# A change to a kernel

A Trainium2 kernel in raw Bass. Each change is traced through the code before it is run; then its result is given, and at the end why.

## The inputs

The reference program's inputs, by name, type and shape:

~~~text
L0_attn_hidden_states: float32 [2, 512, 256]
L0_attn_Wq: float32 [256, 256]
L0_attn_Wk: float32 [256, 64]
L0_attn_Wv: float32 [256, 64]
L0_attn_Wo: float32 [256, 256]
L0_ffn_w_gate_up: float32 [2048, 256]
L0_ffn_w_down: float32 [256, 1024]
L1_attn_W_in: float32 [768, 256]
L1_attn_b_in: float32 [768]
L1_attn_W_out: float32 [256, 256]
L1_attn_b_out: float32 [256]
L1_ffn_router_w: float32 [256, 8]
L1_ffn_gate_w: float32 [8, 256, 512]
L1_ffn_up_w: float32 [8, 256, 512]
L1_ffn_down_w: float32 [8, 512, 256]
~~~

## The kernel

This version passes the check below. Parts that the changes do not touch are left out, as marked.

~~~python
from contextlib import ExitStack
import numpy as np
import concourse.bass as bass
from concourse import mybir
ALU = mybir.AluOpType
ACT = mybir.ActivationFunctionType
F32 = mybir.dt.float32
BF16 = mybir.dt.bfloat16
F32R = mybir.dt.float32r
I32 = mybir.dt.int32
AX = mybir.AxisListType.X
P = 128
B, S, D = 2, 512, 256
TOK = B * S
NT = TOK // P
TB = S // P
KD = D // P
HEADS, KVH, HD = 16, 4, 16
GR = HEADS // KVH
QKH = HEADS + KVH
INTER = 1024
NI = INTER // P
E, EI = 8, 512
# ... lines 24 to 30 left out
ROWS_WARM, TILE_WARM = 4, 8
# ... lines 32 to 37 left out
FIRST_EXPERTS = 3
EMPTYINGS = 4
SURE = TOK // P
VW = 32
QK_AT = 8192 + 2048 + NI * S
WGU_AT = 4096
LN_EPS = 1e-5
UNITS = B * KVH
STEPS = UNITS * TB
# ... lines 47 to 60 left out
        lo, w = cols[name]
# ... lines 62 to 96 left out
    PE = {"prob": .22, "score": .22, "values": .9, "stack_T": .45, "gate": .65, "up": .65, "down": .43, "heads_norm": .43, "max_rows": .22,
          "attn_T": .43, "wo": 1.7, "wo_half": 1.7, "rows_T": .43, "logits": 3.4, "counts": .4}
# ... lines 99 to 104 left out
        kind = item[0]
# ... lines 106 to 113 left out
        if kind in ("gate", "up", "down"):
# ... lines 115 to 120 left out
        if kind in ("stack_T", "attn_T", "wo", "rows_T", "logits", "counts"):
# ... lines 122 to 125 left out
    def other(self, engine, time, what, since=0.):
# ... lines 127 to 129 left out
        kind = item[0]
        if kind in self.PE:
# ... lines 132 to 155 left out
        elif kind in ("heads_norm", "wo"):
            self.other("dve", {"heads_norm": .8, "wo": 1.3}[kind], ("misc",), t)
        elif kind in ("stack_T", "attn_T", "rows_T", "logits"):
# ... lines 159 to 163 left out
        elif kind in ("slots", "norm_sums", "norm_root"):
            self.other("dve", {"slots": .55, "norm_sums": 1.2, "norm_root": .7}[kind], (kind,))
def attention_plan():
# ... lines 167 to 175 left out
    after = {}
# ... lines 177 to 187 left out
    for step, h, stage in ((17, 2, ("attn_T", 0, 0)), (18, 0, ("attn_T", 0, 1)), (18, 2, ("wo", 0, 0)), (19, 1, ("wo", 0, 1)),
                           (19, 0, ("norm_sums", 0, 0)), (19, 3, ("norm_sums", 0, 1)), (20, 0, ("norm_root", 0, 0)),
                           (20, 1, ("norm_root", 0, 1)), (20, 2, ("norm_root", 0, 2)), (20, 3, ("norm_root", 0, 3)),
                           (21, 0, ("norm_apply", 0)),
                           (21, 2, ("rows_T", 0, 0)), (22, 0, ("rows_T", 0, 1)), (22, 2, ("logits", 0)),
                           (23, 1, ("route", 0, 0)), (23, 3, ("route", 0, 1)), (24, 1, ("route", 0, 2)), (24, 3, ("counts", 0)),
                           (24, 3, ("place", 0))):
        due(step, h, stage)
    last = B - 1
    due(STEPS - 4, 3, ("attn_T", last, 0))
# ... lines 198 to 206 stand in the diff
        f = fill.pop(0)
# ... lines 208 to 225 left out
        elif m in (5, 8, 10, 11, 12, 14):
# ... lines 227 to 241 left out
    for n in range(STEPS):
# ... lines 243 to 247 left out
        for hh in range(GR):
            pace = start + (total - start) * (GR * n + hh + 1) / (GR * STEPS)
            items = [("prob", n, hh)]
# ... lines 251 to 262 left out
        emit()
# ... lines 264 to 272 stand in the diff
    plan = attention_plan()
# ... lines 274 to 276 left out
    with ExitStack() as ctx:
        def sb(name, shape, dt=F32):
            return ctx.enter_context(nc.sbuf_tensor(name, shape, dt))
# ... lines 280 to 288 left out
        xnT, x_low_words = two_views("xnT", [P, KD, TOK], [(KD * TOK, F32R)])
        gx = sb("gx", [P, NT, D])
        Wm, _, x_high1, _ = two_views("experts", [P, E * EW], [(QK_AT, F32), (KD * S, F32R), (E * EW - QK_AT - KD * S, F32)])
        Sa, _, w_low_words, _ = two_views("shared", [P, 10240], [(WGU_AT, F32), (2 * KD * INTER, F32R), (10240 - WGU_AT - 2 * KD * INTER, F32)])
# ... lines 293 to 296 left out
        bin_b = late[:, 8 * D:11 * D]
        bout_b = late[:, 11 * D:12 * D]
        router = sb("router", [P, KD, E])
# ... lines 300 to 307 left out
        st1 = sb("st1", [P, 6, NT])
        small = sb("small", [P, 3, 80])
# ... lines 310 to 312 left out
        rsum = sb("rsum", [P, 16])
        nmax = sb("nmax", [P, 16])
# ... lines 315 to 320 stand in the diff
            a = i % XR
# ... lines 322 to 324 left out
        def const(name):
            lo, w = cols[name]
            return cst[:, lo:lo + w]
        PAIRS = (TB + 1) * E
        onehot = ranks[:, TB * E:2 * TB * E]
        def earlier(level, back=0):
            at_ = ((TB - 1) * E, 2 * TB * E + 2 * E, 2 * TB * E + 2 * E + PAIRS)[level] - back * E
            return ranks[:, at_:at_ + PAIRS]
        ident = const("ident")
        wqkv = wl0[:, 0:768].rearrange("p (k n) -> p k n", k=KD)
        wo = wl0[:, 768:1280].rearrange("p (k n) -> p k n", k=KD)
# ... lines 336 to 357 left out
        qkv1 = (stack_words[:, 0:TB * 3 * D].rearrange("p (j n) -> p j n", j=TB), Sa[:, 0:TB * 3 * D].rearrange("p (j n) -> p j n", j=TB))
        kv = Sa[:, 6144:8192].rearrange("p (j n) -> p j n", j=NT)
        rope_t = Sa[:, 4096:6144]
        yg = Sa[:, 0:2048].rearrange("p (j n) -> p j n", j=NT)
        ya = Sa[:, 4096:6144].rearrange("p (j n) -> p j n", j=NT)
        hmT = Sa[:, 8192:9216].rearrange("p (a n) -> p a n", a=2)
# ... lines 364 to 369 stand in the diff
            if (k, lo // INTER) == (KD - 1, 1):
                return w_high_rest[:, lo - INTER:hi - INTER]
# ... lines 372 to 379 left out
        ps = ctx.enter_context(nc.psum_tensor("ps", [P, 8, 512], F32))
# ... lines 381 to 387 stand in the diff
                 "max_done misc_free mparts_ready mrow_psum norm_ready onehot out_ready parts_done parts_in pool_step "
                 "prob_ready product_done product_ready qT_psum qT_ready qk_copied qkv1_copied qkv1_psum qkv1_ready "
# ... lines 390 to 397 left out
        exp_loaded = [sem(f"expert{e}_in") for e in range(E)]
        x_sem = [sem(f"slot_rows_loaded{a}") for a in range(XR)]
        result_sem = [sem(f"results_loaded{q}") for q in range(NT // 2)]
        out_sem = [sem(f"out_stored{q}") for q in range(NT // 2)]
        block = ctx.enter_context(nc.Block())
        def score_at(m):
            u, r = divmod(m, 16)
            return u // KVH, u % KVH, r // TB, r % TB
# ... lines 406 to 413 stand in the diff
                continue
# ... lines 415 to 425 left out
        def place(it):
            if it in end_bank:
# ... lines 428 to 437 stand in the diff
        def stack_copy(n):
# ... lines 439 to 507 left out
        def key_norms(b, eng, ops, chain):
            eng.wait_ge(s["ksum_sq"], b + 1)
            chain(ops.tensor_scalar_max(st1[:, 0, TB * b:TB * b + TB], st1[:, 3, TB * b:TB * b + TB], 1e-24))
            for stage in range(4):
                inverse_root(TB * b, TB * b + TB, stage, ops, chain)
        @block.sync
        def _(sp):
# ... lines 515 to 537 left out
            def expert_here(e):
                sp.wait_ge(exp_loaded[e], 16)
                sp.sem_inc(s["experts_here"], 1)
# ... lines 541 to 543 left out
            sp.wait_ge(s["wo_ready"], B * TB // 2)
            for e in range(E):
                if e == late_expert:
                    sp.wait_ge(s["qT_psum"], KD)
                    sp.wait_ge(s["ksum_sq"], 1)
                    sp.wait_ge(s["kv_ready"], 1)
                sp.dma_start(Wm[:, e * EW:(e + 1) * EW], experts_in[e]).then_inc(exp_loaded[e], 16)
                if e == FIRST_EXPERTS - 1:
                    sp.wait_ge(s["tile_experts"], 1)
                    sp.wait_ge(s["scattered"], 16 * NT)
                    for i in range(XR):
# ... lines 555 to 562 stand in the diff
                if i + XR < MT:
# ... lines 564 to 579 left out
        def _(pool):
# ... lines 581 to 588 left out
            def lower_weights(piece):
                k, lo = weight_pieces[piece]
# ... lines 591 to 593 left out
            def lower_rows(b):
                for k in range(KD):
# ... lines 596 to 598 left out
                    nc.gpsimd.tensor_tensor(x_low(b, k), xk, x_high(b, k).bitcast(F32), ALU.subtract).then_inc(s["x_low_ready"], 1)
# ... lines 600 to 607 left out
            for stage in range(4):
                if stage == 2:
# ... lines 610 to 619 stand in the diff
                pool.wait_ge(s["rows_norm"], NT + TB * (b + 1))
                for j in range(TB * b, TB * b + TB):
                    nc.gpsimd.indirect_dma_start(
# ... lines 623 to 637 stand in the diff
                    out=y_dram[:, :], out_offset=bass.IndirectOffsetOnAxis(ap=slot_row(i, TOKEN_COL, TOKEN_COL + 1).bitcast(I32), axis=0),
                    in_=ysb[:, i % 2, :], in_offset=None, bounds_check=TOK - 1, oob_is_err=False).then_inc(y_store[i % 2], 16)
            def all_stored(n):
                for a in range(2):
                    pool.wait_ge(y_store[a], 16 * ((n + 1 - a) // 2))
# ... lines 643 to 648 stand in the diff
                pool.wait_ge(result_sem[q], 16)
                pool.wait_ge(s["branch_ready"], NT // 2)
# ... lines 651 to 653 left out
        def _(act):
            steps = [0]
            def chain(ins):
# ... lines 657 to 666 stand in the diff
            nc.scalar.activation(identb[:], ident, ACT.Copy).then_inc(s["identb_ready"], 1)
            for k in range(KD):
                act.wait_ge(s["xnT_psum"], k + 1)
                nc.scalar.activation(xnT[:, k, 0:S], ps[:, k, :], ACT.Copy).then_inc(s["xnT_ready"], 1)
            def projections(b):
                lo = 4 - 4 * b
                act.wait_ge(s["qkv_psum"], TB * (b + 1))
                for c in range(2):
                    nc.scalar.activation(qk[:, TB * b + 2 * c:TB * b + 2 * c + 2, :], ps[:, lo + 2 * c:lo + 2 * c + 2, 0:QKH * HD],
                                         ACT.Copy).then_inc(s["qk_copied"], 1)
# ... lines 677 to 679 left out
            def round_weights(piece):
                k, lo = weight_pieces[piece]
# ... lines 682 to 691 left out
            for k in range(KD):
                act.wait_ge(s["xnT_psum"], KD + k + 1)
                nc.scalar.activation(xnT[:, k, S:2 * S], ps[:, KD + k, :], ACT.Copy).then_inc(s["xnT_ready"], 1)
# ... lines 695 to 697 left out
            for to in (3, 4):
                nc.scalar.activation(place_in_stack(to, 0, HEADS), place_in_stack(0, 0, HEADS), ACT.Copy).then_inc(s["slots_copied"], 1)
            projections(1)
            def key_squares(b):
                for j in range(TB * b, TB * b + TB):
# ... lines 703 to 715 stand in the diff
                elif kind == "prob":
                    _, n, hh = it
                    act.wait_ge(s["prob_ready"], 4 * n + hh + 1)
                    if n >= 2 and hh == 0:
                        act.wait_ge(s["values_done"], n - 1)
                    nc.scalar.activation(probs[:, n % 2, hh, :], ps[:, 2 + hh % 2, :], ACT.Exp,
                                         scale=float(HD) ** -0.5).then_inc(s["exp_done"], 1)
                elif kind == "stack_T":
                    _, b, c = it
                    n = stack_order.index(c) if b == 0 else 10 + c
                    if b or n not in (1, 2):
                        src, dst = stacked(b, c, n)
                        act.wait_ge(s["stack_T"], n + 1)
# ... lines 729 to 735 stand in the diff
                    act.wait_ge(s["rows_T"], KD * b + k + 1)
                    nc.scalar.activation(xnT[:, k, S * b:S * b + S], bank, ACT.Copy).then_inc(read, 1)
                elif kind == "logits":
# ... lines 739 to 744 stand in the diff
                    act.wait_ge(s["gate_ready"], c + 1)
# ... lines 746 to 748 left out
                    nc.scalar.activation(tanh_g[:, c % 2, :], ps[:, bank_use[("gate", c)][0], :], ACT.Tanh, scale=0.5).then_inc(s["tanh_done"], 1)
                elif kind == "down" and it[2] == NI - 1:
                    j = it[1]
                    act.wait_ge(s["down_ready"], j + 1)
                    act.wait_ge(s["up_free"], bank_use[("up", NI * (j // TB) + NI - 1)][1] + 1)
# ... lines 754 to 763 left out
                elif kind == "attn_T":
# ... lines 765 to 768 left out
                    bank, read, _ = place(it)
# ... lines 770 to 789 left out
            def tile(i):
                act.wait_ge(s["e_gate"], i + 1)
                if i >= 2:
                    act.wait_ge(s["e_h"], i - 1)
                nc.scalar.activation(tanh_g[:, i % 2, :], ps[:, i % 2, :], ACT.Tanh, scale=0.5).then_inc(s["e_tanh"], 1)
                if i:
                    hmT_copy(i - 1)
                if i + 1 < MT:
                    xsT_copy(i + 1)
                if i:
                    result_tanh(i - 1)
# ... lines 801 to 813 stand in the diff
                        q_copy(n)
            n_tiles = act.value_load(tiles_n[0:1, 0:1], min_val=SURE, max_val=MT)
            tiles_from(act, n_tiles, SURE, tile, rest)
        @block.vector
        def _(dve):
# ... lines 819 to 823 left out
            def norm_sums(j0, j1):
# ... lines 825 to 830 left out
            def norm_root(b, stage):
                j0, j1 = TB * b, TB * b + TB
                if stage == 0:
                    chain(nc.vector.tensor_scalar_add(st1[:, 0, j0:j1], mv[:, j0:j1, 1], LN_EPS))
                inverse_root(j0, j1, stage, nc.vector, chain)
# ... lines 836 to 844 stand in the diff
                dve.wait_ge(x_in_s[b], 16)
                norm_sums(TB * b, TB * b + TB)
# ... lines 847 to 849 left out
            def lower_weights(piece):
                k, lo = weight_pieces[piece]
                dve.wait_ge(s["w_high_ready"], piece + 1)
                w = wgu[:, k, lo:lo + INTER]
                nc.vector.tensor_tensor(w_low(k, lo, lo + INTER), w, w_high(k, lo, lo + INTER).bitcast(F32), ALU.subtract).then_inc(s["w_low_ready"], 1)
# ... lines 855 to 860 left out
            def qkv1_bias(j):
                dve.wait_ge(s["qkv1_psum"], j + 1)
                if j == 0:
                    dve.wait_ge(s["stack_T"], 10 * B)
                nc.vector.tensor_tensor(qkv1[j // TB][:, j % TB, :], qkv1_bank(j).rearrange("p a n -> p (a n)")[:, 0:3 * D], bin_b, ALU.add
                                        ).then_inc(s["qkv1_ready"], 1)
            def rope1(b, part):
                r2 = qkv1[b][:, :, 0:2 * D].rearrange("p j (q n) -> p j q n", q=2)
                rot = r2[:, :, :, 0:ROT]
                pair = rot.rearrange("p j q (r two) -> p j q r two", two=2)
                n_ = TB * 2 * ROT
                ta = rope_t[:, 0:n_].rearrange("p (j q n) -> p j q n", j=TB, q=2)
                tb = rope_t[:, n_:2 * n_].rearrange("p (j q n) -> p j q n", j=TB, q=2)
                tbp = tb.rearrange("p j q (r two) -> p j q r two", two=2)
                half = [P, TB, 2, ROT // 2]
                angle = lambda name, shape: const(name).rearrange("p (j o n) -> p j o n", j=TB, o=1).to_broadcast(shape)
                if part:
                    nc.vector.tensor_tensor(rot, ta, tb, ALU.add).then_inc(s["rope_q"], 1)
# ... lines 879 to 885 stand in the diff
                chain(nc.vector.tensor_tensor(tbp[:, :, :, :, 1], pair[:, :, :, :, 0], angle("sin1o", half), ALU.mult))
            region1 = small[:, 2, 40:48]
# ... lines 888 to 891 left out
            def route(b, stage):
                lg = small[:, 0, 32 * b:32 * b + 32]
                l3 = lg.rearrange("p (j e) -> p j e", j=TB)
                best = small[:, 0, 64:64 + TB].rearrange("p (j o) -> p j o", o=1)
# ... lines 896 to 902 stand in the diff
                    chain(nc.vector.tensor_tensor(l3, l3, prob.to_broadcast([P, TB, E]), ALU.is_ge))
                elif stage == 1:
# ... lines 905 to 929 left out
            for it in plan:
# ... lines 931 to 939 left out
                elif kind == "stack_T" and it[1] == 0:
                    n = stack_order.index(it[2])
                    if n in (1, 2):
                        src, dst = stacked(0, it[2], n)
                        dve.wait_ge(s["stack_T"], n + 1)
                        nc.vector.tensor_copy(dst, src.rearrange("p (h s) -> p h s", h=2)).then_inc(s["stack_copied2"], 1)
                elif kind == "slots":
                    to, of = it[1:]
                    dve.wait_ge(s["parts_in"], B)
                    nc.vector.tensor_copy(place_in_stack(to, 0, HEADS), place_in_stack(of, 0, HEADS)).then_inc(s["slots_copied"], 1)
                elif kind == "norm_sums":
                    _, b, c = it
                    dve.wait_ge(s["x1_part"], TB // 2 * b + c + 1)
                    norm_sums(TB * b + 2 * c, TB * b + 2 * c + 2)
# ... lines 954 to 960 stand in the diff
# ... lines 961 to 967 left out
                    nc.vector.tensor_tensor(mparts[:, :, 2, :], r0, mparts[:, :, 1, :], ALU.subtract).then_inc(s["mparts_ready"], 1)
# ... lines 969 to 1001 left out
                    nc.vector.tensor_copy(oTs, ps[:, 4, :]).then_inc(s["heads_copied"], 1)
# ... lines 1003 to 1013 left out
                elif kind == "wo":
# ... lines 1015 to 1023 left out
                    bank, read, value = place(it)
# ... lines 1025 to 1034 stand in the diff
                    route(it[1], it[2])
                elif kind == "place":
                    row_tails(it[1])
                    place_rows(it[1], misc, s["misc_free"])
                elif kind == "routing_start":
# ... lines 1040 to 1046 stand in the diff
            b3 = big.rearrange("p (e k) -> p e k", e=E)
# ... lines 1048 to 1067 left out
            nc.vector.tensor_scalar_min(tile_e[:], tr, float(E - 1))
            chain(nc.vector.tensor_reduce(column(at_row), rows, AX, ALU.add))
# ... lines 1070 to 1078 stand in the diff
                    ins = nc.vector.scalar_tensor_tensor(kv[:, j0, :], kv[:, j, :], st1[:, 4, j:j + 1], kv[:, j0, :], ALU.mult, ALU.add)
                    if j < j0 + TB - 1:
                        chain(ins)
# ... lines 1082 to 1088 stand in the diff
            def branch(c):
                two = lambda a: a[:, 2 * c:2 * c + 2, 0:D]
                bank = ps[:, 7, :].rearrange("p (j n) -> p j n", j=2)
                dve.wait_ge(s["branch_psum"], c + 1)
                nc.vector.tensor_tensor(two(gx), bank, bout_b.rearrange("p (o n) -> p o n", o=1).to_broadcast([P, 2, D]), ALU.add
# ... lines 1094 to 1104 stand in the diff
                    dve.wait_ge(y_store[k % 2], 16 * (k // 2))
                nc.vector.tensor_scalar_mul(ysb[:, k % 2, :], ps[:, 6, 0:D], slot_row(k, PROB_COL, PROB_COL + 1)).then_inc(s["y_half"], 1)
                dve.wait_ge(s["y_tanh"], k + 1)
                nc.vector.scalar_tensor_tensor(ysb[:, k % 2, :], ytanh, 1.0, ysb[:, k % 2, :], ALU.add, ALU.mult).then_inc(s["y_ready"], 1)
            def tile(i):
                dve.wait_ge(s["e_tanh"], i + 1)
                if i >= 2:
                    dve.wait_ge(s["hm_T"], i - 1)
                nc.vector.scalar_tensor_tensor(gated[:, i % 2, :], tanh_g[:, i % 2, :], 1.0, ps[:, i % 2, :], ALU.add, ALU.mult
                                               ).then_inc(s["e_gated"], 1)
                dve.wait_ge(s["e_gated"], i + 1)
                dve.wait_ge(s["e_up"], i + 1)
                nc.vector.tensor_tensor(hm[:, i % 2, :], gated[:, i % 2, :], ps[:, 2 + i % 2, :], ALU.mult).then_inc(s["e_h"], 1)
                if i:
# ... lines 1119 to 1130 stand in the diff
                    elif kind == "branch":
                        branch(n)
            n_tiles = dve.value_load(tiles_n[0:1, 0:1], min_val=SURE, max_val=MT)
            tiles_from(dve, n_tiles, SURE, tile, lambda i: result(i - 1))
            def total(q):
                if q == NT // 2 - 1:
# ... lines 1137 to 1150 left out
        def _(pe):
            def keep_warm(n, bank):
                for _ in range(n):
                    nc.tensor.transpose(ps[:, bank, 0:P], ident, ident)
# ... lines 1155 to 1180 left out
            def wo_product(b, c, a, k, bank):
                at_ = P * (2 * c + a)
                return nc.tensor.matmul(bank[:, D * a:D * a + D], anT[:, k, at_:at_ + P], wo[:, k, :],
                                        start=k == 0 and a == 0, stop=k == KD - 1 and a == 1)
            def qkv(j, part):
                bank = qkv1_bank(j)
                if part:
                    pass
                elif j == 0:
                    pe.wait_ge(s["layer1_loaded"], 64)
                    for bk in (6, 7):
# ... lines 1192 to 1202 stand in the diff
                if part == 2:
                    last.then_inc(s["qkv1_psum"], 1)
            def counts(b, bank):
                pe.wait_ge(s["onehot"], b + 1)
                nc.tensor.matmul(bank[:, 0:PAIRS], const("ones"), earlier(2), start=True, stop=False)
                nc.tensor.matmul(bank[:, 0:TB * E], const("before"), onehot, start=False, stop=True).then_inc(s["counts"], 1)
            for it in plan:
# ... lines 1210 to 1213 left out
                elif kind == "stack_T":
# ... lines 1215 to 1227 left out
                    for a in range(2):
                        for t in range(TB):
                            at_ = (a * TB + t) * P
                            last = nc.tensor.transpose(src[:, at_:at_ + P], stack[:, QKH * t + 2 * c + a, :], identb[:])
                    last.then_inc(s["stack_T"], 1)
                elif kind == "rows_T":
                    _, b, k = it
                    bank = place(it)[0]
# ... lines 1236 to 1239 left out
                    last.then_inc(s["rows_T"], 1)
                elif kind == "logits":
# ... lines 1242 to 1244 left out
                    bank = place(it)[0]
                    if bank is misc:
                        pe.wait_ge(*place(("rows_T", b, KD - 1))[1:])
                    for k in range(KD):
# ... lines 1249 to 1256 stand in the diff
                    b, g, hh, t = score_at(m)
# ... lines 1258 to 1263 left out
                    if m == 16 * KVH:
                        pe.wait_ge(s["misc_free"], misc_use[("stack_T", 1, 9)] + 1)
# ... lines 1266 to 1308 left out
                elif kind == "attn_T":
                    _, b, k = it
                    bank = place(it)[0]
# ... lines 1312 to 1368 left out
                        ins.then_inc(s["down_ready"], 1)
# ... lines 1370 to 1379 stand in the diff
                    pe.wait_ge(s["xsT_ready"], i)
                for k in range(KD):
                    last = nc.tensor.transpose(ps[:, 4, P * k:P * k + P], slot_row(i, P * k, P * k + P), ident)
                last.then_inc(s["xs_T"], 1)
# ... lines 1384 to 1390 left out
            def down(i):
                pe.wait_ge(s["hmT_ready"], i + 1)
# ... lines 1393 to 1399 stand in the diff
                last.then_inc(s["e_down"], 1)
            base = {}
            def tile(i):
                chosen = pe.value_load(tile_e[0:1, i:i + 1], min_val=0, max_val=E - 1)
                pe.wait_ge(s["experts_here"], chosen + 1)
                base[i] = chosen * EW
                pe.wait_ge(s["xsT_ready"], i + 1)
                if i >= 2:
                    pe.wait_ge(s["e_gated"], i - 1)
                for k in range(KD):
                    last = nc.tensor.matmul(ps[:, i % 2, :], xsT[:, i % 2, P * k:P * k + P], Wm[:, bass.ds(base[i] + EI * k, EI)],
                                            start=k == 0, stop=k == KD - 1)
                last.then_inc(s["e_gate"], 1)
                if i:
# ... lines 1414 to 1419 stand in the diff
                last.then_inc(s["e_up"], 1)
                if i + 1 < MT:
                    rows_T(i + 1)
                if i:
                    down(i - 1)
            def q_T(n):
                b, k = divmod(n, KD)
                pe.wait_ge(s["rope_q"], b + 1)
                if n == B * KD - 1:
                    pe.wait_ge(s["qT_ready"], n)
                for t in range(TB):
# ... lines 1431 to 1443 stand in the diff
                pe.wait_ge(s["wsc_ready"], KD * (2 * c // TB + 1))
# ... lines 1445 to 1474 stand in the diff
                down(i - 1)
# ... lines 1476 to 1507 left out
~~~

## The check

Each version is built for the chip and then run in the instruction-level simulator with its race detector on. The run must end, and the outputs must be finite and agree with the reference within bounds. A version can fail by a data race, a semaphore race, a deadlock, NaN or inf, wrong values, a read of memory that it has not written, or a refusal by the build. The simulator fills memory that was never written with NaN and refuses most reads of bytes that still belong to an earlier tile.

## Change 1, to the kernel above

~~~diff
--- before.py
+++ after.py
@@ -198,9 +198,9 @@
     due(STEPS - 3, 3, ("wo_half", last))
     qkv1 = [("qkv1", j, part) for j in range(TB) for part in range(3)]
     end = [("heads_out", UNITS - 1), qkv1[0], ("heads_norm", UNITS - 1), qkv1[1], ("routing_start",), ("attn_T", last, 1), qkv1[2],
-           ("wo", last, 0), ("norm_sums", last, 0), ("wo", last, 1), ("norm_sums", last, 1),
-           *[("norm_root", last, stage) for stage in range(4)], ("norm_apply", last), *qkv1[3:],
-           ("rows_T", last, 0), ("rows_T", last, 1), ("rope1", 0, 0), ("logits", last)]
+           ("qkv1_out", 0), ("wo", last, 0), ("norm_sums", last, 0), ("wo", last, 1), ("norm_sums", last, 1), qkv1[3], ("raw_T", 0),
+           *qkv1[4:6], ("raw_T", 1), ("qkv1_out", 1), qkv1[6], ("raw_logits",), *[("norm_root", last, stage) for stage in range(4)],
+           ("norm_apply", last), *qkv1[7:9], ("qkv1_out", 2), qkv1[9], ("rows_T", last, 0), ("rows_T", last, 1)]
     plan = []
     def emit():
         nonlocal spent
@@ -264,9 +264,11 @@
     plan += [("values", STEPS - 1)] + end
     assert not after
     return plan
-def side_work(i):
-    return {0: [("squares", 1), ("sum_tiles", 0), ("q_T", 2), ("q_T", 3), ("sum", 0)], 1: [("norm", 1), ("branch", 0)],
-            2: [("branch", 1), ("sum", 1)], 3: [("branch", 2)], 4: [("branch", 3)]}.get(i, [])
+PE_BETWEEN = {2: [("q_T", 3)], 3: [("branch", 0)], 4: [("branch", 1)], 5: [("branch", 2)], 6: [("branch", 3)]}
+PE_AFTER = {1: [("q_T", 2)], 2: [("sum", 0)], 4: [("sum", 1)]}
+DVE_AFTER = {0: [("rope", 1), ("product", 1)], 1: [("sum_tiles", 0)], 2: [("sum", 0)], 3: [("branch", 0), ("sum_tiles", 1)],
+             4: [("branch", 1), ("sum", 1)], 5: [("branch", 2)], 6: [("branch", 3)]}
+ACT_AFTER = {1: [("q_T", 2), ("squares", 1)], 2: [("q_T", 3)]}
 def two_gated_blocks(nc, x_in, wqkv_in, wo_in, wgu_in, wdn_in, win_in, bin_in, wout_in, bout_in,
                      router_in, experts_in, const_in, empty_in, out):
     cols, cwidth = const_columns()
@@ -315,6 +317,7 @@
         nres = sb("nres", [P, 2, 16])
         mparts = sb("mparts", [P, TB, SPLIT, GR], BF16)
         acol = sb("acol", [P, 4])
+        router_c = sb("router_c", [P, KD, E])
         tile_r = sb("tile_r", [P, MT], I32)
         ranks = sb("ranks", [P, 160])
         def slot_row(i, lo=0, hi=RW):
@@ -364,6 +367,7 @@
         wsc = Sa[:, 3072:4096].rearrange("p (b k n) -> p b k n", b=B, k=KD)
         ysb = bin_b[:, 0:2 * D].rearrange("p (a n) -> p a n", a=2)
         ytanh = bin_b[:, 2 * D:3 * D]
+        rawT = Sa[:, 2048:3072].rearrange("p (c k n) -> p c k n", c=2, k=KD)
         squares = wl0[:, 1024:1280]
         hm = wl0[:, 0:1024].rearrange("p (a n) -> p a n", a=2)
         def w_high(k, lo, hi):
@@ -381,7 +385,7 @@
         misc = ps[:, 5, :]
         miscb = misc.bitcast(BF16)
         x_in_s = [sem(f"x_loaded{b}") for b in range(B)]
-        names = ("acol_psum acol_ready act_step attn_T_ready bias_added branch_free branch_psum branch_ready "
+        names = ("raw_T raw_ready router_mean router_centred logits_scaled gates_ready acol_psum acol_ready act_step attn_T_ready bias_added branch_free branch_psum branch_ready "
                  "const_loaded cos1 counts down_ready down_tanh dve_step e_down e_gate e_gated e_h e_tanh e_up "
                  "early_gate_free early_up_free end_free exp_done experts_here first_part gate_free gate_ready heads_T "
                  "heads_copied hmT_ready hm_T identb_ready ksum_sq kv_ready kv_summed late_loaded layer1_loaded logits "
@@ -406,8 +410,7 @@
         bank_use = {}
         uses = {2: 0, 3: 0, 6: 0, 7: 0}
         misc_use = {}
-        end_bank = {("attn_T", B - 1, 1): 2, ("wo", B - 1, 0): 0, ("wo", B - 1, 1): 1, ("rows_T", B - 1, 0): 0, ("rows_T", B - 1, 1): 1,
-                    ("logits", B - 1): 2}
+        end_bank = {("attn_T", B - 1, 1): 2, ("wo", B - 1, 0): 0, ("wo", B - 1, 1): 1, ("rows_T", B - 1, 0): 0, ("rows_T", B - 1, 1): 1}
         end_use = {it: n for n, it in enumerate(end_bank)}
         for it in plan:
             if it in end_bank:
@@ -428,10 +431,10 @@
                 return ps[:, end_bank[it], :], s["end_free"], end_use[it] + 1
             return misc, s["misc_free"], misc_use[it] + 1
         q_bank = (0, 1, 7, 7)
-        def biased(j):
-            return j + 1 if j < 1 else j
+        def qkv1_evacuated(j):
+            return (s["qkv1_copied"], j) if 1 <= j < TB else (s["qkv1_ready"], max(j - TB + 2, 1))
         def qkv1_bank(j):
-            lo = 6 if j % 2 == 0 else 3
+            lo = 6 if j % 2 == 0 else 2
             return ps[:, lo:lo + 2, :]
         free_sem = {2: s["early_gate_free"], 3: s["early_up_free"], 6: s["gate_free"], 7: s["up_free"]}
         stack_order = list(STACK_ORDER)
@@ -555,8 +558,9 @@
                         if i == 3:
                             sp.wait_ge(s["qkv1_psum"], NT)
                         load_rows(i)
-                    for a in range(FIRST_EXPERTS):
-                        expert_here(a)
+                        if i == 0:
+                            for a in range(FIRST_EXPERTS):
+                                expert_here(a)
             for e in range(FIRST_EXPERTS, E):
                 expert_here(e)
             def reload_rows(i):
@@ -610,10 +614,9 @@
                     pool.wait_ge(s["mparts_ready"], 1)
                 prepare(1, stage, pool, nc.gpsimd, chain)
             lower_rows(1)
-            def key_times_value(b):
-                pool.wait_ge(s["rope_q"], b + 1)
-                nc.gpsimd.tensor_tensor(kv[:, TB * b:TB * b + TB, :], qkv1[b][:, :, D:2 * D], qkv1[b][:, :, 2 * D:3 * D], ALU.mult
-                                        ).then_inc(s["kv_ready"], 1)
+            pool.wait_ge(s["router_mean"], 1)
+            nc.gpsimd.tensor_tensor(router_c[:], router[:], small[:, 1, 0:E].rearrange("p (o e) -> p o e", o=1).to_broadcast([P, KD, E]),
+                                    ALU.subtract).then_inc(s["router_centred"], 1)
             def scatter(b):
                 pool.wait_ge(s["slots"], b + 1)
                 pool.wait_ge(s["slots_emptied"], 16 * EMPTYINGS)
@@ -623,15 +626,9 @@
                         out=xs_dram[:, :], out_offset=bass.IndirectOffsetOnAxis(ap=smi[:, j:j + 1], axis=0),
                         in_=xn[:, j, :], in_offset=None).then_inc(s["scattered"], 16)
             scatter(0)
-            pool.wait_ge(s["qkv1_copied"], 1)
-            pool.wait_ge(s["layer1_loaded"], 64)
-            nc.gpsimd.tensor_tensor(qkv1[0][:, 1, :], qkv1[0][:, 1, :], bin_b, ALU.add).then_inc(s["bias_added"], 1)
-            pool.wait_ge(s["bias_added"], 1)
             scatter(1)
-            key_times_value(0)
             key_norms(0, pool, nc.gpsimd, chain)
             pool.sem_inc(s["norm_ready"], 1)
-            key_times_value(1)
             def store(i):
                 pool.wait_ge(s["y_ready"], i + 1)
                 nc.gpsimd.indirect_dma_start(
@@ -643,6 +640,9 @@
                 pool.sem_inc(s["results_stored"], 1)
             for i in range(SURE):
                 store(i)
+                if i == 0:
+                    key_norms(1, pool, nc.gpsimd, chain)
+                    pool.sem_inc(s["norm_ready"], 1)
             n_tiles = pool.value_load(tiles_n[0:1, 0:1], min_val=SURE, max_val=MT)
             tiles_from(pool, n_tiles, SURE, store, all_stored)
             for q in range(NT // 2 - 1, NT // 2):
@@ -657,10 +657,9 @@
                 steps[0] += 1
                 ins.then_inc(s["act_step"], 1)
                 act.wait_ge(s["act_step"], steps[0])
-            def apply_norm(b):
+            def apply_norm(b, lo, hi):
                 act.wait_ge(s["std_ready"], B + b + 1)
-                act.wait_ge(s["up_ready"], NI)
-                for j in range(TB * b, TB * b + TB):
+                for j in range(TB * b + lo, TB * b + hi):
                     nc.scalar.activation(xn[:, j, 0:D], x[:, j, :], ACT.Identity, scale=st1[:, 4, j:j + 1], bias=st1[:, 5, j:j + 1]
                                          ).then_inc(s["rows_norm"], 1)
             act.wait_ge(s["const_loaded"], 16)
@@ -703,13 +702,21 @@
                     act.wait_ge(s["rope_q"], b + 1)
                     chain(nc.scalar.activation(squares, qkv1[b][:, j % TB, D:2 * D], ACT.Square, accum_out=st1[:, 2, j:j + 1]))
                 nc.scalar.activation(st1[:, 3, TB * b:TB * b + TB], st1[:, 2, TB * b:TB * b + TB], ACT.Copy).then_inc(s["ksum_sq"], 1)
+            def qkv1_out(j):
+                act.wait_ge(s["qkv1_psum"], j + 1)
+                act.wait_ge(s["stack_T"], 10 * B)
+                nc.scalar.activation(qkv1[0][:, j, :], qkv1_bank(j).rearrange("p a n -> p (a n)")[:, 0:3 * D], ACT.Copy
+                                     ).then_inc(s["qkv1_copied"], 1)
             for it in plan:
                 kind = it[0]
-                if kind == "qkv1" and it[1:] == (1, 2):
-                    act.wait_ge(s["qkv1_psum"], 2)
-                    act.wait_ge(s["stack_T"], 10 * B)
-                    nc.scalar.activation(qkv1[0][:, 1, :], qkv1_bank(1).rearrange("p a n -> p (a n)")[:, 0:3 * D], ACT.Copy
-                                         ).then_inc(s["qkv1_copied"], 1)
+                if kind == "qkv1_out" and it[1]:
+                    qkv1_out(it[1])
+                elif kind == "raw_T":
+                    c = it[1]
+                    act.wait_ge(s["raw_T"], c + 1)
+                    act.wait_ge(s["values_done"], STEPS)
+                    nc.scalar.activation(rawT[:, c, :, :], ps[:, (5, 1)[c], :].rearrange("p (k n) -> p k n", k=KD), ACT.Copy
+                                         ).then_inc(s["raw_ready"], 1)
                 elif kind == "round":
                     act.wait_ge(s["parts_done"], 1)
                     round_rows(*it[1:])
@@ -729,7 +736,13 @@
                         nc.scalar.activation(dst, src.rearrange("p (h s) -> p h s", h=2), ACT.Copy
                                              ).then_inc(s["misc_free" if b else "stack_copied"], 1)
                 elif kind == "norm_apply" and it[1] < B - 1:
-                    apply_norm(it[1])
+                    act.wait_ge(s["up_ready"], NI)
+                    apply_norm(it[1], 0, TB)
+                elif kind == "norm_apply":
+                    act.wait_ge(s["logits_scaled"], 1)
+                    nc.scalar.activation(small[:, 0, 32:64], small[:, 0, 32:64], ACT.Exp, scale=-1.0).then_inc(s["gates_ready"], 1)
+                    act.wait_ge(s["up_ready"], B * NI)
+                    apply_norm(it[1], TB // 2, TB)
                 elif kind == "rows_T":
                     _, b, k = it
                     bank, read, _ = place(it)
@@ -739,6 +752,7 @@
                     b = it[1]
                     bank, read, _ = place(it)
                     act.wait_ge(s["logits"], b + 1)
+                    nc.scalar.activation(small[:, 1, 0:E], bank[:, 32:32 + E], ACT.Copy, scale=1.0 / D).then_inc(s["router_mean"], 1)
                     nc.scalar.activation(small[:, 0, 32 * b:32 * b + 32], bank[:, 0:32], ACT.Exp, scale=-1.0).then_inc(read, 1)
                 elif kind == "gate" and it[2] == KD - 1:
                     c = it[1]
@@ -801,13 +815,14 @@
             def rest(i):
                 hmT_copy(i - 1)
                 result_tanh(i - 1)
+            qkv1_out(3)
             key_squares(0)
             for n in range(KD):
                 q_copy(n)
             xsT_copy(0)
             for i in range(SURE):
                 tile(i)
-                for kind, n in side_work(i):
+                for kind, n in ACT_AFTER.get(i, ()):
                     if kind == "squares":
                         key_squares(n)
                     elif kind == "q_T":
@@ -836,9 +851,9 @@
                 if stage == 3:
                     nc.vector.scalar_tensor_tensor(st1[:, 5, j0:j1], mv[:, j0:j1, 0], -1.0, st1[:, 4, j0:j1], ALU.mult, ALU.mult
                                                    ).then_inc(s["std_ready"], 1)
-            def apply_norm(layer, b):
+            def apply_norm(layer, b, n=TB):
                 dve.wait_ge(s["std_ready"], B * layer + b + 1)
-                for j in range(TB * b, TB * b + TB):
+                for j in range(TB * b, TB * b + n):
                     nc.vector.tensor_scalar(xn[:, j, 0:D], x[:, j, :], st1[:, 4, j:j + 1], st1[:, 5, j:j + 1], ALU.mult, ALU.add
                                             ).then_inc(s["rows_norm"], 1)
             for b in range(B):
@@ -879,7 +894,7 @@
                     return
                 if b:
                     dve.wait_ge(s["rope_q"], b)
-                dve.wait_ge(s["qkv1_ready"], biased(TB * b + TB - 1))
+                dve.wait_ge(*qkv1_evacuated(TB * b if b == 0 else NT - 1))
                 dve.wait_ge(s["bias_added"], 1)
                 nc.vector.tensor_tensor(ta, rot, angle("cos1", [P, TB, 2, ROT]), ALU.mult)
                 nc.vector.tensor_tensor(tbp[:, :, :, :, 0], pair[:, :, :, :, 1], angle("sin1e", half), ALU.mult)
@@ -896,7 +911,10 @@
                 prob = xn[:, TB * b:TB * b + TB, PROB_COL:PROB_COL + 1]
                 desc = const("desc").rearrange("p (o e) -> p o e", o=1).to_broadcast([P, TB, E])
                 if stage == 0:
-                    dve.wait_ge(*place(("logits", b))[1:])
+                    if b == 0:
+                        dve.wait_ge(*place(("logits", b))[1:])
+                    else:
+                        dve.wait_ge(s["gates_ready"], 1)
                     chain(nc.vector.tensor_scalar_add(lg, lg, 1.0))
                     chain(nc.vector.reciprocal(lg, lg))
                     chain(nc.vector.tensor_reduce(prob, l3, AX, ALU.max))
@@ -954,7 +972,12 @@
                 elif kind == "norm_root":
                     norm_root(it[1], it[2])
                 elif kind == "norm_apply" and it[1] == B - 1:
-                    apply_norm(1, it[1])
+                    dve.wait_ge(s["std_ready"], 2 * B)
+                    dve.wait_ge(s["logits"], B)
+                    nc.vector.tensor_tensor(small[:, 0, 32:64].rearrange("p (j e) -> p j e", j=TB), ps[:, 5, 0:32].rearrange("p (j e) -> p j e", j=TB),
+                                            st1[:, 4, TB:NT].rearrange("p (j o) -> p j o", o=1).to_broadcast([P, TB, E]), ALU.mult
+                                            ).then_inc(s["logits_scaled"], 1)
+                    apply_norm(1, it[1], TB // 2)
                 elif kind == "max_parts":
                     u = it[1]
                     dve.wait_ge(s["max_done"], 16 * (u + 1))
@@ -1025,10 +1048,8 @@
                     nc.vector.tensor_tensor(t, t, bank, ALU.mult).then_inc(read, 1)
                     dve.wait_ge(read, value)
                     nc.vector.scalar_tensor_tensor(xx, t, 0.25, xx, ALU.mult, ALU.add).then_inc(s["x1_part"], 1)
-                elif kind == "qkv1" and it[2] == 2 and it[1] != 1:
-                    qkv1_bias(it[1])
-                elif kind == "rope1":
-                    rope1(it[1], it[2])
+                elif kind == "qkv1_out" and it[1] == 0:
+                    qkv1_bias(0)
                 elif kind == "route":
                     if it[2] == 0:
                         dve.wait_ge(s["late_loaded"], 32)
@@ -1040,7 +1061,6 @@
                     row_tails(B - 1)
             for stage in range(3):
                 route(B - 1, stage)
-            rope1(0, 1)
             place_rows(B - 1, ps[:, 5, :], None)
             tot = small[:, 2, 0:E]
             big = small[:, 0, 0:E * NT]
@@ -1070,9 +1090,13 @@
             chain(nc.vector.tensor_tensor(at_row, at_row, const("tile_row"), ALU.add))
             nc.vector.tensor_copy(tiles_n[:], end[:, E - 1:E])
             nc.vector.tensor_scalar_min(tile_r[:], at_row, float(SLOTS - P)).then_inc(s["tile_experts"], 1)
-            qkv1_bias(TB)
+            def product(b):
+                dve.wait_ge(s["rope_q"], b + 1)
+                nc.vector.tensor_tensor(kv[:, TB * b:TB * b + TB, :], qkv1[b][:, :, D:2 * D], qkv1[b][:, :, 2 * D:3 * D], ALU.mult
+                                        ).then_inc(s["kv_ready"], 1)
             def sum_tiles(b):
                 dve.wait_ge(s["kv_ready"], b + 1)
+                dve.wait_ge(s["norm_ready"], b + 1)
                 j0 = TB * b
                 chain(nc.vector.tensor_scalar_mul(kv[:, j0, :], kv[:, j0, :], st1[:, 4, j0:j0 + 1]))
                 for j in range(j0 + 1, j0 + TB):
@@ -1082,7 +1106,7 @@
                 ins.then_inc(s["kv_summed"], 1)
             def scaled_output(b):
                 dve.wait_ge(s["acol_psum"], b + 1)
-                nc.vector.tensor_copy(acol[:, KD * b:KD * b + KD], ps[:, 7, 0:KD]).then_inc(s["acol_ready"], 1)
+                nc.vector.tensor_copy(acol[:, KD * b:KD * b + KD], ps[:, 6, D:D + KD]).then_inc(s["acol_ready"], 1)
                 dve.wait_ge(s["acol_ready"], b + 1)
                 for k in range(KD):
                     nc.vector.tensor_scalar_mul(wsc[:, b, k, :], wout[:, k, :], acol[:, KD * b + k:KD * b + k + 1]).then_inc(s["wsc_ready"], 1)
@@ -1094,11 +1118,17 @@
                                         ).then_inc(s["branch_free"], 1)
                 dve.wait_ge(s["branch_free"], c + 1)
                 nc.vector.tensor_tensor(two(gx), two(gx), two(xn), ALU.add).then_inc(s["branch_ready"], 1)
+            dve.wait_ge(s["qkv1_copied"], TB - 1)
+            nc.vector.tensor_tensor(qkv1[0][:, 1:TB, :], qkv1[0][:, 1:TB, :],
+                                    bin_b.rearrange("p (o n) -> p o n", o=1).to_broadcast([P, TB - 1, 3 * D]), ALU.add).then_inc(s["bias_added"], 1)
+            qkv1_bias(TB)
             qkv1_bias(TB + 1)
+            rope1(0, 0)
             qkv1_bias(TB + 2)
+            rope1(0, 1)
             qkv1_bias(TB + 3)
+            product(0)
             rope1(1, 0)
-            rope1(1, 1)
             def result(k):
                 dve.wait_ge(s["e_down"], k + 1)
                 if k >= 2:
@@ -1119,12 +1149,12 @@
                     result(i - 1)
             for i in range(SURE):
                 tile(i)
-                for kind, n in side_work(i):
-                    if kind == "norm":
-                        key_norms(n, dve, nc.vector, chain)
-                        sum_tiles(n)
+                for kind, n in DVE_AFTER.get(i, ()):
+                    if kind == "rope":
+                        rope1(n, 1)
+                    elif kind == "product":
+                        product(n)
                     elif kind == "sum_tiles":
-                        dve.wait_ge(s["norm_ready"], 1)
                         sum_tiles(n)
                     elif kind == "sum":
                         scaled_output(n)
@@ -1192,11 +1222,11 @@
                         pe.wait_ge(free_sem[bk], uses[bk])
                 elif j == 1:
                     pe.wait_ge(s["exp_done"], GR * STEPS)
-                    pe.wait_ge(s["heads_copied"], UNITS)
-                elif j == 3:
-                    pe.wait_ge(s["qkv1_copied"], 1)
+                    pe.wait_ge(s["end_free"], 1)
                 else:
-                    pe.wait_ge(s["qkv1_ready"], biased(j - 2))
+                    pe.wait_ge(*qkv1_evacuated(j - 2))
+                    if j == TB:
+                        pe.wait_ge(*place(("rows_T", B - 1, KD - 1))[1:])
                 for lo, hi, a, k in (((0, 512, 0, 0),), ((0, 512, 0, 1),), ((512, 768, 1, 0), (512, 768, 1, 1)))[part]:
                     last = nc.tensor.matmul(bank[:, a, 0:hi - lo], xnT[:, k, P * j:P * j + P], win[:, k, lo:hi],
                                             start=k == 0, stop=k == KD - 1)
@@ -1249,8 +1279,31 @@
                         pe.wait_ge(*place(("rows_T", b, k))[1:])
                         for t in range(TB):
                             j = TB * b + t
-                            last = nc.tensor.matmul(bank[:, E * t:E * t + E], xnT[:, k, P * j:P * j + P], router[:, k, :],
-                                                    start=k == 0 and t == 0, stop=k == KD - 1 and t == TB - 1)
+                            nc.tensor.matmul(bank[:, E * t:E * t + E], xnT[:, k, P * j:P * j + P], router[:, k, :],
+                                             start=k == 0 and t == 0, stop=False)
+                    for k in range(KD):
+                        last = nc.tensor.matmul(bank[:, E * TB:E * TB + E], const("ones"), router[:, k, :], start=False, stop=k == KD - 1)
+                    last.then_inc(s["logits"], 1)
+                elif kind == "raw_T":
+                    c = it[1]
+                    pe.wait_ge(s["x1_part"], TB // 2 * (B - 1) + c + 1)
+                    if c:
+                        pe.wait_ge(*place(("wo", B - 1, 1))[1:])
+                    else:
+                        pe.wait_ge(s["misc_free"], len(misc_use))
+                    for k in range(KD):
+                        for a in range(2):
+                            at_ = P * (2 * k + a)
+                            last = nc.tensor.transpose(ps[:, (5, 1)[c], at_:at_ + P], x[:, TB + 2 * c + a, P * k:P * k + P], ident)
+                    last.then_inc(s["raw_T"], 1)
+                elif kind == "raw_logits":
+                    pe.wait_ge(s["raw_ready"], 2)
+                    pe.wait_ge(s["router_centred"], 1)
+                    for k in range(KD):
+                        for j in range(TB):
+                            c, a = divmod(j, 2)
+                            last = nc.tensor.matmul(ps[:, 5, E * j:E * j + E], rawT[:, c, k, P * a:P * a + P], router_c[:, k, :],
+                                                    start=k == 0 and j == 0, stop=k == KD - 1 and j == TB - 1)
                     last.then_inc(s["logits"], 1)
                 elif kind == "score":
                     m = it[1]
@@ -1370,10 +1423,11 @@
             def whole_qkv(j):
                 for part in range(3):
                     qkv(j, part)
-            whole_qkv(TB)
             counts(B - 1, ps[:, 5, :])
-            whole_qkv(TB + 1)
-            whole_qkv(TB + 2)
+            qkv(TB - 1, 1)
+            qkv(TB - 1, 2)
+            for j in range(TB, NT):
+                whole_qkv(j)
             def rows_T(i):
                 pe.wait_ge(x_sem[i % XR], 16 * (i // XR + 1))
                 if i:
@@ -1393,7 +1447,7 @@
                 if i:
                     pe.wait_ge(s["y_half"], i)
                 else:
-                    pe.wait_ge(s["qkv1_ready"], biased(NT - 1))
+                    pe.wait_ge(*qkv1_evacuated(NT - 2))
                 for k in range(KE):
                     last = nc.tensor.matmul(ps[:, 6, 0:D], hmT[:, i % 2, P * k:P * k + P],
                                             Wm[:, bass.ds(base[i] + 2 * KD * EI + D * k, D)], start=k == 0, stop=k == KE - 1)
@@ -1414,6 +1468,9 @@
                     hidden_T(i - 1)
                 if i >= 2:
                     pe.wait_ge(s["e_h"], i - 1)
+                if i == 0:
+                    pe.wait_ge(*qkv1_evacuated(NT - 1))
+                side_work(PE_BETWEEN.get(i, ()))
                 for k in range(KD):
                     last = nc.tensor.matmul(ps[:, 2 + i % 2, :], xsT[:, i % 2, P * k:P * k + P], Wm[:, bass.ds(base[i] + EI * (KD + k), EI)],
                                             start=k == 0, stop=k == KD - 1)
@@ -1431,13 +1488,9 @@
                     last = nc.tensor.transpose(ps[:, q_bank[n], P * t:P * t + P], qkv1[b][:, t, P * k:P * k + P], ident)
                 last.then_inc(s["qT_psum"], 1)
             def token_sum(b):
-                if b:
-                    pe.wait_ge(s["branch_free"], 2)
-                else:
-                    pe.wait_ge(s["qT_ready"], B * KD)
                 pe.wait_ge(s["kv_summed"], b + 1)
                 for k in range(KD):
-                    last = nc.tensor.matmul(ps[:, 7, k:k + 1], kv[:, TB * b, P * k:P * k + P], const("ones")[:, 0:1],
+                    last = nc.tensor.matmul(ps[:, 6, D + k:D + k + 1], kv[:, TB * b, P * k:P * k + P], const("ones")[:, 0:1],
                                             start=True, stop=True)
                 last.then_inc(s["acol_psum"], 1)
             def branch(c):
@@ -1445,30 +1498,31 @@
                 pe.wait_ge(s["qT_ready"], KD * (2 * c // TB + 1))
                 if c:
                     pe.wait_ge(s["branch_free"], c)
+                else:
+                    pe.wait_ge(s["qT_ready"], B * KD)
                 for a in range(2):
                     j = 2 * c + a
                     for k in range(KD):
                         last = nc.tensor.matmul(ps[:, 7, D * a:D * a + D], xnT[:, k, P * j:P * j + P], wsc[:, j // TB, k, :],
                                                 start=k == 0, stop=k == KD - 1)
                 last.then_inc(s["branch_psum"], 1)
-            whole_qkv(TB + 3)
-            q_T(0)
-            q_T(1)
-            pe.wait_ge(s["qkv1_ready"], biased(NT - 1))
-            keep_warm(ROWS_WARM, 3)
-            rows_T(0)
-            keep_warm(TILE_WARM, 3)
-            pe.wait_ge(s["tile_experts"], 1)
-            pe.wait_ge(s["qT_ready"], KD)
-            for i in range(SURE):
-                tile(i)
-                for kind, n in side_work(i):
+            def side_work(items):
+                for kind, n in items:
                     if kind == "sum":
                         token_sum(n)
                     elif kind == "q_T":
                         q_T(n)
                     elif kind == "branch":
                         branch(n)
+            q_T(0)
+            pe.wait_ge(s["tile_experts"], 1)
+            rows_T(0)
+            q_T(1)
+            keep_warm(TILE_WARM, 5)
+            pe.wait_ge(s["qT_ready"], KD)
+            for i in range(SURE):
+                tile(i)
+                side_work(PE_AFTER.get(i, ()))
             n_tiles = pe.value_load(tiles_n[0:1, 0:1], min_val=SURE, max_val=MT)
             def rest(i):
                 hidden_T(i - 1)
~~~

### Trace

1. Hunks in order.
- Plan tail: `qkv1_out`, `raw_T` and `raw_logits` items enter; `("logits", last)` and `rope1` leave.
- Four side-work tables replace `side_work`.
- `router_c` [P,2,8] is new, and `rawT` is a view of `Sa[2048:3072]`.
- Seven semaphores are new: `raw_T raw_ready router_mean router_centred logits_scaled gates_ready`, with `bias_added` moved to Vector.
- `end_bank` loses logits; `qkv1_evacuated` replaces `biased`; the odd `qkv1_bank` moves from banks 3,4 to 2,3.
- SP announces experts after row load 0.
- Pool centres the router, drops the bias and products, and gains `key_norms(1)`.
- Scalar gets `qkv1_out(1..3)`, the raw copies, half of the last norm and the last exponent.
- Vector gets scaled logits, `product`, a new bias op, and `acol` read from bank 6.
- PE gets raw transposes and logits, a new qkv order, and `token_sum` in bank 6, columns 256 and 257.

2. Router algebra. The ones product gives the column sums of the router; `scale=1.0 / D` makes means. (x−m)·s·r summed over D equals s·x·(r−mean r), so `router_c` with the `st1[:, 4]` multiply is right. In the misc bank, `start=k == 0 and t == 0` clears the bits once, so columns 32:40 overwrite and then add. The Trainium skill's PSUM page describes exactly that. Pool reads after `router_mean` 1, and the router load is ordered through PE and Scalar.

3. Does `rawT` collide with `qkv1[1]` (`Sa[0:3072]`)? Rows 2 and 3 of it cover 1536:3072. `qkv1_bias(6)` writes there after `qkv1_psum` 7, which PE raises after `raw_logits`. Closed. The raw copies wait for `values_done` STEPS, covering the earlier use of that range as far as printed.

4. Bank 5. `raw_T` 0 waits for all misc uses; Scalar copies; `raw_logits` waits for `raw_ready` 2; Vector reads after `logits` 2; `counts` waits for `onehot` 2, behind that read; `keep_warm(TILE_WARM, 5)` follows `tile_experts`. Each handover has a wait. Bank 1: `raw_T` 1 waits for the reader of `wo` 1, and `rows_T` 1 comes after `raw_ready` 2 in PE order.

5. qkv counts. `qkv1_copied` reaches 3 (j=1,2,3); `qkv1_ready` reaches 5 (j=0,4,5,6,7). `qkv1_evacuated(0)` asks ready 1; (1),(2),(3) ask copied 1,2,3; (4) asks ready 2; (7) asks ready 5. Trips: j=2 waits ready 1, j=3 copied 1, j=4 copied 2 and `end_free` 5, j=6 ready 2, j=7 ready 3. These match the banks reused. j=1 needs bank 2 from `attn_T` (`end_free` 1) and banks 2,3 from the exponents. `rope1(0,0)` waits ready 1 and `bias_added` 1, covering all four rows.

6. `rows_norm` now has two incrementers for b=1. The wait of 12 for b=0 could only be met early if Vector ran b=1 first; Vector waits for `logits` 2, which PE raises after `logits` 0, behind Scalar's b=0 rows. The wait of 16 is the total. No semaphore race here.

7. Is there a cycle? Scalar's last `norm_apply` needs `logits_scaled`; Vector needs `logits` 2; PE needs `raw_ready` 2 (Scalar, earlier in plan) and `router_centred` (Pool). It runs forward. Tile phase: `q_T(2)` after PE tile 1 needs `rope_q` 2, from Vector after tile 0. `q_T(3)` in tile 2 needs Scalar's copy after its tile 1. `branch(0)` in tile 3 needs `wsc_ready` 2, from Vector after tile 2, fed by `token_sum(0)` after PE tile 2. `sum_tiles(1)` needs `norm_ready` 2: Pool after store 0, `ksum_sq` 2 from Scalar after tile 1. No cycle in the printed lines. The value of `late_expert` is left out; its three waits are met before PE tile 0, provided that row load 0 is not behind them.

8. `token_sum` in bank 6. The old code used bank 7 with waits `branch_free` 2 or `qT_ready`; both waits are removed. Question: who else uses bank 6 when the sum is written? `down(i - 1)` ends PE's `tile(i)` and writes `ps[:, 6, 0:D]`, raising `e_down`. `PE_AFTER[2]` issues `token_sum(0)` directly after `tile(2)`, that is directly after `down(1)`. Its only wait is `kv_summed` 1, which Vector raises after its tile 1. Vector's `result(1)` sits in Vector's `tile(2)`: it waits for `e_down` 2, then reads `ps[:, 6, 0:D]`. The matmul writing `ps[:, 6, D + k:D + k + 1]` comes after the one that raised `e_down` 2. Nothing puts it before or after that read.

9. Does the column split close it? Bytes are disjoint: 0:256 against 256:258. `start=True` clears the bits of the whole bank, yet `down(1)` is finished and no group is open, so sums stay right. But the skill's PSUM page states that a TensorE write and a VectorE read in one bank and quadrant collide even at disjoint columns, and that the guard must be per bank and quadrant. Both accesses span all partitions.

10. The reverse pair. `scaled_output(0)` reads `ps[:, 6, D:D + KD]` after Vector's tile 2. PE's `down(2)` in `tile(3)` writes bank 6 and shows a wait for `y_half` 2, raised by `result(1)` before `scaled_output(0)`. However `tile(3)` on PE first runs `branch(0)`, waiting for `wsc_ready` 2, raised after the `acol` read. This direction closes for b=0. For b=1, `token_sum(1)` follows `tile(4)`; `down(4)` in `tile(5)` comes after `branch(2)`, waiting for `wsc_ready` 4: closed too. The forward pair of step 8 recurs at `token_sum(1)` against `result(3)`, where `kv_summed` 2 comes from Vector after tile 3, which holds only `result(2)`.

11. Other accesses. `key_norms(1)` overwrites `st1[:, 4, 4:8]` after `rows_norm` 16 in `scatter(1)`: closed. `ysb` overwrites `bin_b` on Vector behind the bias ops. Up into banks 2,3 waits for ready 5. These hold.

12. Weighing: arithmetic, counts and progress hold, so values and deadlock are unlikely. The one unclosed place is `token_sum` in bank 6 beside Vector's read of `down`'s result, unordered on every schedule, though at disjoint columns. The forecast is a bank conflict reported as a race; the remaining doubt is whether the two tiny matmuls count as overlapping the read.

Verdict before the run: it fails with a data race (chance of passing: 40 in 100).

### Result

The version failed with a data race.

~~~text
PsumBankConflict: PSUM bank conflict (core 0): DVE READ(ps) and the earlier PE WRITE(ps) both use PSUM bank 6, partitions 0-31, and nothing orders them: the earlier instruction is PE instruction #1086 and engine DVE is only synchronized with PE instructions through #1084.
Prior Instruction I-4366 :  PE Matmult out=[dt.float32@ps_set+3329:[[4096, 128], [1, 1]]] in=[dt.float32@cst_set+256:[[1598, 128], [1, 1]], dt.float32@shared_set+6272:[[10240, 128], [1, 128]]] start_tensor_calc=True stop_tensor_calc=True tile_size=(128, 128) tile_position=(0, 0)  update:S[acol_psum]++1
Current Instruction I-2340 : DVE TensorScalarPtr wait:S[e_down]>=2 out=[dt.float32@late_weights_set+2304:[[3072, 128], [1, 256]]] in=[dt.float32@ps_set+3072:[[4096, 128], [1, 256]], dt.float32@xs_set+517:[[780, 128], [1, 1]]] op0=AluOpType.mult reverse0=False op1=AluOpType.bypass reverse1=False apply_transpose=False is_tensor_scalar_addr=False is_scalar_tensor_tensor=False is_tensor_tensor_scan=False negate_second_output=False  update:S[y_half]++1
~~~

## Trying a fix

Step 8 found it: PE #1086 is `token_sum(0)`'s second matmul, `ps+3329` being bank 6, column 257; DVE's read under `e_down` 2 is `result(1)`, synchronized through #1084 only. The sum must wait for `down`'s reader, which raises `y_half`, at both calls; the patch adds a wait for Scalar's `y_tanh` as well.

~~~diff
--- before.py
+++ after.py
@@ -1490,4 +1490,6 @@
             def token_sum(b):
                 pe.wait_ge(s["kv_summed"], b + 1)
+                pe.wait_ge(s["y_half"], 2 * b + 2)
+                pe.wait_ge(s["y_tanh"], 2 * b + 2)
                 for k in range(KD):
                     last = nc.tensor.matmul(ps[:, 6, D + k:D + k + 1], kv[:, TB * b, P * k:P * k + P], const("ones")[:, 0:1],
~~~

Sums 0 and 1 follow `down(1)` and `down(3)`, so counts 2 and 4 cover the Vector read. Both engines reach these counts in tiles 2 and 4 from PE work already issued, so no cycle appears, and the next increments need a later `down`. The reverse direction is held by `wsc_ready`. A later fault in the tile phase, hidden by this stop, is the remaining risk. Chance of passing: 85 in 100.

The patched version passed the check.

The run confirms that the two waits clear the reported pair and expose no later fault; nothing was run on a chip. The patch cures the fault: `y_half` orders the sums after Vector's reads in `result(1)` and `result(3)`. The `y_tanh` wait rests on `result_tanh`, whose body is left out, and was not tested alone.

## Why change 1 failed

The deciding rule is in the message and on the Trainium skill's PSUM page: accesses by two engines to one bank and quadrant need ordering, even at disjoint columns. Before the change the sums went to bank 7, behind `qT_ready` or `branch_free` 2, while `down`'s results stayed in bank 6.

A chip would be harmed if the two overlap: the PSUM page reports `PSUM_COLLISION`, status 1004 and wrong data in the read. Not run on a chip.

The trace in hindsight. Steps 8 and 9 decided it: the forward pair `token_sum(0)` against `result(1)`, then the bank-and-quadrant rule for disjoint columns.

Step 1 is false in "Seven semaphores are new": six names are added, and `bias_added` was already there.

As reader of `down`'s result, steps 8 to 12 weigh only Vector. Scalar's `result_tanh` reads `ysb`, not bank 6; its body is left out.

Step 12's doubt, whether the tiny matmuls count as overlapping the read, is settled for the checker: an unordered pair in one bank is enough.

Step 10's second case, `token_sum(1)` against `result(3)`, follows from the code, but the failing run stopped before it. The patched version orders it with `y_half` 4.

Step 6 leans on left-out lines for PE's wait in `rows_T`, and step 11 on the unprinted body of `inverse_root`. Step 7 says that the value of `late_expert` is left out.

To carry over. When a matmul output moves into spare columns of a PSUM bank that another engine reads or writes, check that semaphores, directly or through a chain, order the write with each such access in the same quadrants, because disjoint columns of one bank and quadrant still conflict.
